# A change to a kernel

A Trainium2 kernel in raw Bass. Each change is traced through the code before it is run; then its result is given, and at the end why.

## The inputs

From the reference program:

~~~python
kernel_name = 'mk_xattn_ffn_d2_seqx_r8_beb0a2'
~~~

The reference program's inputs, by name, type and shape:

~~~text
x: float32 [16, 128, 256]
ctx_512: float32 [16, 128, 64]
L0_ffn_classifier_w: float32 [12, 256]
L0_ffn_e_score_correction_bias: float32 [12]
L0_ffn_gate_w: float32 [8, 128, 256]
L0_ffn_up_w: float32 [8, 128, 256]
L0_ffn_down_w: float32 [8, 256, 128]
L1_xattn_Wq: float32 [2048, 256]
L1_xattn_w_kc_q: float32 [16, 128, 192]
L1_xattn_w_kc_kv: float32 [16, 128, 64]
L1_xattn_W_qr: float32 [16, 192, 64]
L1_xattn_W_kr: float32 [16, 64, 64]
L1_xattn_Wo: float32 [256, 2048]
L1_ffn_w_gate: float32 [1024, 256]
L1_ffn_w_up: float32 [1024, 256]
L1_ffn_w_down: float32 [256, 1024]
~~~

## The kernel

This version passes the check below. Parts that the changes do not touch are left out, as marked.

~~~python
from contextlib import ExitStack
import concourse.bass as bass
import numpy as np
from concourse import mybir
F32 = mybir.dt.float32
F32R = mybir.dt.float32r
BF16 = mybir.dt.bfloat16
U32 = mybir.dt.uint32
ALU = mybir.AluOpType
ACT = mybir.ActivationFunctionType
AX = mybir.AxisListType
B, S, E = 16, 128, 256
# ... lines 13 to 15 left out
GROUPS = B // 4
PRODUCTS = ((0, 0), (0, 1), (1, 0))
KV, G, D = 8, 4, 8
# ... lines 19 to 23 left out
EXPERTS, ZERO, INTER = 8, 4, 128
# ... lines 25 to 29 left out
FFN, MX = 1024, 32
EXPONENT = 0x7F800000
SCALE_STEPS = 4
CHUNK, MX_STEPS = 3 * 128, SCALE_STEPS + 5
def wait(engine, semaphore, value):
    if isinstance(value, int) and value <= 0:
        return
    engine.wait_ge(semaphore, value)
def inside(n, count):
    return not isinstance(n, int) or 0 <= n < count
def spread(ap, axis, count):
    v = ap.unsqueeze(axis)
    shape = list(v.shape)
    shape[axis] = count
    return v.to_broadcast(shape)
def run_of(ap, j, count=4):
    return ap.rearrange("p (j b) s -> p j b s", b=count)[:, j, :, :]
def load_stage(nc, m, d):
    with ExitStack() as scope:
        sem = lambda name: scope.enter_context(nc.semaphore(name))
# ... lines 50 to 52 left out
        def _(sp):
# ... lines 54 to 61 left out
            sp.dma_start(m.wraw[:, 0:2048].rearrange("p (k n) -> p k n", k=HALVES), d["gate"]).then_inc(m.experts_loaded, 16)
# ... lines 63 to 92 left out
def reciprocal_deviation(pool, m, var_made, sequences=slice(0, B), before=0):
    pool.tensor_scalar(m.var[:, sequences], m.mv[:, sequences, 1], EPS, None, ALU.add).then_inc(var_made, 1)
# ... lines 95 to 97 left out
def grouped_attention(nc, m):
    scale = float(D) ** -0.5
    with ExitStack() as scope:
        sb = lambda name, shape, dt=F32: scope.enter_context(nc.sbuf_tensor(name, shape, dt))
        sem = lambda name: scope.enter_context(nc.semaphore(name))
# ... lines 103 to 112 left out
        bank = lambda k: m.bank(k)
# ... lines 114 to 127 left out
        def steps(engine, body, first=lambda: None, last=lambda: None):
# ... lines 129 to 141 left out
        def _(pe):
            def body(n, par):
                old = 1 - par
                if inside(n - 1, B):
                    pe.wait_ge(max_made, 8 * n)
                    wait(pe, q_kept_a, n + 1 if inside(n, B) else n)
                    for g in range(G):
                        t = pe.transpose(maxima_t[0:KV, g * S:(g + 1) * S], negmax[old][:, g, :], m.ident[:, :])
                    t.then_inc(max_turned, 1)
                for k in range(KV + 1):
                    if inside(n, B) and k < KV:
                        half, g = k // G, k % G
                        if k == 0:
                            pe.wait_ge(q_kept_a, n + 1)
                            pe.wait_ge(bd_made, 2 * n + 1)
                        if k == G:
                            pe.wait_ge(q_kept_v, n + 1)
                            pe.wait_ge(bd_made, 2 * n + 2)
                        wait(pe, max_made, 8 * n + k - 1)
                        pe.matmul(scores[k % 2], qt[par][0:QROWS, half, g, :],
                                  bd[par][0:QROWS, half, :, :].rearrange("p k t -> p (k t)"),
                                  start=True, stop=True).then_inc(scored, 1)
                    if k == 0 and inside(n - 2, B):
                        turn_output(n - 2, par)
                    if inside(n - 1, B) and k > 0:
                        half, j = (k - 1) // KV4, (k - 1) % KV4
                        if j == 0:
                            pe.wait_ge(max_kept[half], n)
                        wait(pe, exp_made, 8 * (n - 1) + k - 2)
                        pe.matmul(scores_t[(k - 1) % 2], bd[old][:, half, j, :],
                                  qt[old][:, half, :, :].rearrange("p g s -> p (g s)"),
                                  start=True, stop=True).then_inc(scored_t, 1)
                        if k > 1:
                            product(n - 1, old, k - 2)
                    if k == KV - 2 and inside(n + 1, B):
                        turn_queries(n + 1, old)
                if inside(n - 1, B):
                    product(n - 1, old, KV - 1)
# ... lines 180 to 205 left out
        def _(act):
            def body(n, par):
                old = 1 - par
                if inside(n - 2, B):
                    act.wait_ge(weighted, 8 * n - 8)
                    wait(act, out_turned, n - 2)
                    act.activation(osb[:, :], out_t[0:VCOLS, :], ACT.Copy).then_inc(out_kept, 1)
                if inside(n - 1, B):
                    act.wait_ge(max_turned, n)
                    keep_maxima(old, 0)
                if isinstance(n, int) and n < 2:
                    act.wait_ge(m.keys_loaded[0 if n < 1 else 1], 16)
                if isinstance(n, int) and n == -1:
                    round_keys(0)
                for k in range(KV):
                    if k == 3 and inside(n + 2, B):
                        round_keys(n + 2)
                    if inside(n - 1, B):
                        act.wait_ge(scored_t, 8 * (n - 1) + k + 1)
                        wait(act, weighted, 8 * (n - 1) + k - 1)
                        act.activation(pt[k % 2][:, :], scores_t[k % 2], ACT.Exp, scale=scale).then_inc(exp_made, 1)
                    if k == 1 and inside(n - 1, B):
                        keep_maxima(old, 1)
                    if k == 0 and inside(n + 1, B):
                        act.wait_ge(y_made, n + 2)
                        wait(act, q_turned, 2 * n)
                        act.activation(ysplit[old][:, :, 0:2, :].bitcast(F32R),
                                       spread(y[:, :].rearrange("s (a c) -> s a c", a=2 * G), 2, 2),
                                       ACT.Copy).then_inc(y_hi, 1)
                    if k == KV - 2 and inside(n + 1, B):
                        act.wait_ge(q_turned, 2 * n + 3)
                        wait(act, scored_t, 8 * (n - 1) + KV4)
                        act.activation(qt[old][0:QROWS, 0, :, :].rearrange("p g s -> p (g s)"), q_t[0][0:QROWS, :],
                                       ACT.Copy).then_inc(q_kept_a, 1)
            def round_keys(n):
                act.activation(m.kt[:, n, :, :], m.ktraw[:, n, :, :], ACT.Copy).then_inc(keys_hi, 1)
            def keep_maxima(par, half):
                act.activation(qt[par][QROWS:AROWS, half, :, :].rearrange("p g s -> p (g s)"), maxima_t[0:KV, :],
                               ACT.Copy).then_inc(max_kept[half], 1)
            steps(act, body)
        @block.vector
        def _(dve):
            def body(n, par):
                old = 1 - par
                if isinstance(n, int) and n == 1:
                    dve.wait_ge(m.var_made, 4)
                if isinstance(n, int) and n == -1:
                    split_keys(0)
                if inside(n + 1, B):
                    wait(dve, y_hi, n + 1)
                    wait(dve, y_split, n + 1)
                    dve.tensor_scalar(y[:, :], m.x[:, n + 1, :], m.mv[:, n + 1, 0:1], m.rstd[:, n + 1, :],
                                      ALU.subtract, ALU.mult).then_inc(y_made, 1)
                for k in range(KV):
                    if inside(n, B):
                        dve.wait_ge(scored, 8 * n + k + 1)
                        half, g = k // G, k % G
                        if k == 0:
                            wait(dve, max_turned, n - 1)
                        dve.tensor_reduce(negmax[par][:, g, half * KV4:(half + 1) * KV4],
                                          scores[k % 2].rearrange("s (k t) -> s k t", k=KV4),
                                          AX.X, ALU.max, negate=True).then_inc(max_made, 1)
                    if 1 <= k <= 4 and inside(n - 2, B):
                        finish(n - 2, k - 1)
                    if k == 5 and inside(n + 2, B):
                        split_keys(n + 2)
                    if k == 2 and inside(n + 1, B):
                        dve.wait_ge(y_hi, n + 2)
                        dve.wait_ge(y_made, n + 2)
                        dve.tensor_tensor(ysplit[old][:, :, 2, :], y[:, :].rearrange("s (a c) -> s a c", a=2 * G),
                                          ysplit[old][:, :, 0, :],
                                          ALU.subtract).then_inc(y_split, 1)
                if inside(n + 1, B):
                    dve.wait_ge(q_turned, 2 * n + 4)
                    wait(dve, scored_t, 8 * n)
                    dve.tensor_copy(qt[old][0:QROWS, 1, :, :].rearrange("p g s -> p (g s)"),
                                    q_t[1][0:QROWS, :]).then_inc(q_kept_v, 1)
# ... lines 283 to 290 left out
            def finish(n, part):
                o = out_s[:, 0:G * VCOLS].rearrange("s (g k d) -> s g k d", g=G, k=KV)
                if part == 0:
                    dve.wait_ge(out_turned, n + 1)
                    dve.reciprocal(rec[:, :, :], o[:, :, :, D]).then_inc(rec_made, 1)
                elif part == 1:
                    dve.wait_ge(rec_made, n + 1)
                    wait(dve, x_made, n)
                    dve.tensor_tensor(att[:, :, :, :], o[:, :, :, 0:D],
                                      spread(rec[:, :, :], 3, D), ALU.mult).then_inc(normed, 1)
                elif part == 2:
                    dve.wait_ge(normed, n + 1)
                    dve.tensor_tensor(m.x[:, n, :], m.x[:, n, :],
                                      att[:, :, :, :].rearrange("s g k d -> s (g k d)"), ALU.add).then_inc(x_made, 1)
# ... lines 305 to 310 left out
        def _(pool):
            def body(n, par):
                pool.wait_ge(keys_lo, n + 1)
                for half in range(2):
                    wait(pool, scored_t, 8 * (n - 2) + KV4 * (half + 1))
                    pause(half)
                    pool.tensor_tensor(bd[par][:, half, :, :], spread(m.kt[:, n, half, :].bitcast(F32), 1, KV4),
                                       m.diag[0:AROWS, half * KV4:(half + 1) * KV4].unsqueeze(2)
                                       .to_broadcast([AROWS, KV4, S]), ALU.mult).then_inc(bd_made, 1)
                wait(pool, weighted, 8 * (n - 1))
                flat = va[par][:, :, :].rearrange("s k c -> s (k c)")
                for k in range(KV):
                    c = k * (VCOLS + D + 1)
                    t = pool.tensor_copy(flat[:, c:c + D], m.c[:, n, k * D:(k + 1) * D])
                    if k == KV - 1:
                        t.then_inc(va_made, 1)
                if isinstance(n, int) and n == 0:
                    pool.wait_ge(m.stats_made, B)
                    reciprocal_deviation(pool, m, m.var_made, slice(4, B), 2)
                elif isinstance(n, int) and n == 1:
                    pool.wait_ge(m.experts_loaded, 64)
                    split_weights(0)
                    split_weights(1)
                else:
                    split_weights(n)
# ... lines 336 to 342 left out
            def pause(k):
                pool.tensor_tensor(m.pool_pause[:, k:k + 1], m.minus_half[:, 0:1], m.minus_half[:, 0:1], ALU.add)
# ... lines 345 to 366 left out
def turn_rows(nc, m, routes=False, start=None):
    with ExitStack() as scope:
        sb = lambda name, shape, dt=F32: scope.enter_context(nc.sbuf_tensor(name, shape, dt))
        sem = lambda name: scope.enter_context(nc.semaphore(name))
# ... lines 371 to 378 left out
        before = 0 if routes else PAIRS
        wait_buffer = lambda engine, used, n: wait(engine, used, before + n if n > 0 else 0)
# ... lines 381 to 412 left out
        def _(act):
            def keep_logits(j):
                act.wait_ge(logits_made, j + 1)
                act.activation(m.logits_t[:, j, :], logit_ps[j % 2], ACT.Copy).then_inc(logits_kept, 1)
            for n in range(PAIRS):
                act.wait_ge(y_turned, before + n + 1)
                act.activation(pair(0, n), y_ps[n % BUFFERS], ACT.Copy).then_inc(y_hi, 1)
# ... lines 420 to 425 left out
        def _(dve):
            def normalise(n):
                wait_buffer(dve, y_turned, n - BUFFERS + 1)
                for b in range(2):
                    dve.tensor_scalar(y[n % BUFFERS][:, b, :], m.x[:, 2 * n + b, :], m.mv[:, 2 * n + b, 0:1],
                                      m.rstd[:, 2 * n + b, :], ALU.subtract, ALU.mult).then_inc(y_made, 1)
# ... lines 432 to 454 left out
        then(dve.scalar_tensor_tensor(out=r.number[:, :, :], in0=mask[:, :, :], scalar=-2.0 * ROUTES,
                                      in1=spread(m.route_number[:, :], 1, B), op0=ALU.mult, op1=ALU.add))
# ... lines 457 to 462 left out
    then(dve.scalar_tensor_tensor(out=r.e[:, :, :], in0=r.e[:, :, :], scalar=TOP_SCALE, in1=r.first[:, :, :],
                                  op0=ALU.mult, op1=ALU.mult))
def routed_experts(nc, m, d):
    with ExitStack() as scope:
        sb = lambda name, shape, dt=F32: scope.enter_context(nc.sbuf_tensor(name, shape, dt))
        sem = lambda name: scope.enter_context(nc.semaphore(name))
        N = 4 * S
# ... lines 470 to 477 left out
        tanh = [sb(f"tanh{i}", [INTER, N]) for i in range(2)]
        gated = [sb(f"gated{i}", [INTER, N]) for i in range(2)]
# ... lines 480 to 485 left out
        scale, inverse = sb("mx_scale", [128, CHUNK // MX]), sb("mx_inverse", [128, CHUNK // MX])
        gate_ps, up_ps = [m.bank(0), m.bank(2)], [m.bank(1), m.bank(3)]
# ... lines 488 to 494 left out
        gate_made, up_made, tanh_made, gated_made, inner_made = (
            sem(n) for n in ("e_gate", "e_up", "e_tanh", "e_gated", "e_inner"))
        weight_spread, h_made, h_hi, h_lo, down_made = (sem(n) for n in ("e_weight", "e_h", "e_h_hi", "e_h_lo", "e_down"))
# ... lines 498 to 503 left out
        def steps(engine, step, routes=lambda: None):
# ... lines 505 to 531 left out
        def _(pe):
# ... lines 533 to 542 left out
            def step(u, j, x):
                par, old = x % 2, 1 - x % 2
                if inside(u, UNITS):
                    wait(pe, inner_made, u - 1)
                    wait(pe, h_made, u - 1)
# ... lines 548 to 554 left out
                if inside(u - 1, UNITS):
                    if not inside(u, UNITS):
                        pe.wait_ge(h_made, u - 1)
# ... lines 558 to 585 left out
        def _(act):
            def routes():
                for g in range(GROUPS):
                    act.wait_ge(w_turned, g + 1)
                    act.activation(weights_t[:, g, :], m.bank(6 + g % 2)[0:WROWS, :], ACT.Copy).then_inc(w_hi, 1)
            def step(u, j, x):
                par, old = x % 2, 1 - x % 2
                if inside(u, UNITS):
                    act.wait_ge(gate_made, u + 1)
                    wait(act, gated_made, u - 1)
                    act.activation(tanh[par][:, :], gate_ps[par], ACT.Tanh, scale=0.5).then_inc(tanh_made, 1)
                if inside(u - 1, UNITS):
                    act.wait_ge(h_made, u)
                    wait(act, down_made, u - 2)
                    act.activation(ht[old][:, 0, :], h[old][:, :], ACT.Copy).then_inc(h_hi, 1)
                if x % 2 == 0 and inside(u - 2, UNITS):
                    c = 4 * j + x // 2
                    act.wait_ge(mx_turned, c)
                    act.activation(m.wq[:, :, :].rearrange("p i (c n) -> p c i n", n=128)[:, c - 1, :, :],
                                   mx_ps.rearrange("p (i n) -> p i n", i=3), ACT.Copy).then_inc(mx_kept, 1)
# ... lines 606 to 609 left out
        def _(dve):
            count = [0]
            def then(instruction):
                count[0] += 1
                instruction.then_inc(route, 1)
                dve.wait_ge(route, count[0])
# ... lines 616 to 620 left out
            def step(u, j, x):
                par, old = x % 2, 1 - x % 2
                if inside(u, UNITS):
                    dve.wait_ge(tanh_made, u + 1)
                    wait(dve, inner_made, u - 1)
                    dve.scalar_tensor_tensor(out=gated[par][:, :], in0=tanh[par][:, :], scalar=1.0, in1=gate_ps[par],
                                             op0=ALU.add, op1=ALU.mult).then_inc(gated_made, 1)
                    dve.wait_ge(gated_made, u + 1)
                    dve.wait_ge(up_made, u + 1)
                    wait(dve, h_made, u - 1)
                    dve.scalar_tensor_tensor(out=inner[par][:, :], in0=gated[par][:, :], scalar=0.5, in1=up_ps[par],
                                             op0=ALU.mult, op1=ALU.mult).then_inc(inner_made, 1)
                if inside(u - 1, UNITS):
# ... lines 634 to 636 left out
                    dve.tensor_tensor(h[old][:, :], inner[old][:, :], weight_ps, ALU.mult).then_inc(h_made, 1)
# ... lines 638 to 641 left out
                if x == 1 and inside(j - 1, GROUPS):
# ... lines 643 to 647 left out
                    dve.tensor_tensor(group, group, down_ps, ALU.add).then_inc(x_made, 1)
# ... lines 649 to 653 left out
            def mx_then(instruction, c, k, before):
                instruction.then_inc(mx_step, 1)
                dve.wait_ge(mx_step, MX_STEPS * c + before + k)
            def block_powers(u, j, x):
# ... lines 658 to 661 left out
                then = lambda k, instruction: mx_then(instruction, c, k, 0)
                w = raw[buf][:, (x // 2) % 2, :]
                then(1, dve.tensor_reduce(scale[:, :], w.rearrange("p (n c) -> p n c", c=MX), AX.X, ALU.max,
                                          apply_absolute_value=True))
                block_scale(dve, then, scale[:, :], inverse[:, :], 1.0)
            def quantise(u, j, x):
                c, w = 4 * j + x // 2, raw[(x // 4) % 2][:, (x // 2) % 2, :]
                then = lambda k, instruction: mx_then(instruction, c, k, SCALE_STEPS)
# ... lines 670 to 675 left out
                then(4, dve.scalar_tensor_tensor(out=w, in0=power[:, :], scalar=-big, in1=shifted[:, :],
                                                 op0=ALU.mult, op1=ALU.add))
                then(5, dve.tensor_scalar(w, w, 6.0, -6.0, ALU.min, ALU.max))
            dve.wait_ge(logits_turned, 1)
            then(dve.tensor_reduce(r.total[:, :], logit_ps, AX.X, ALU.max))
            dve.tensor_tensor(r.biased[:, :, :], logit_ps, spread(r.total[:, :], 2, ROUTES), ALU.subtract).then_inc(centred, 1)
            dve.wait_ge(exp_made, 1)
            choose_routes(dve, m, r, then)
            dve.wait_ge(w_zero, 1)
            for rows in (0, LO):
                then(dve.tensor_copy(weights[:, :, rows:rows + EXPERTS], r.e[:, :, 0:EXPERTS]))
            then(dve.tensor_reduce(r.total[:, :], r.e[:, :, EXPERTS:], AX.X, ALU.add))
# ... lines 688 to 691 left out
        def _(pool):
            pool.memset(weights[:, :, :], 0.0).then_inc(w_zero, 1)
            pool.tensor_tensor(select[:, :, :], spread(m.ident[0:WROWS, 0:EXPERTS], 2, 128),
                               spread(m.ident[0:WROWS, LO:WROWS], 2, 128), ALU.add).then_inc(selected, 1)
            pool.wait_ge(route, ROUTE_STEPS)
            pool.tensor_tensor(factor[:, :, 0], r.total[:, :], m.rstd[:, :, 0], ALU.mult).then_inc(affine, 1)
            pool.wait_ge(affine, 1)
            pool.tensor_tensor(offset[:, :, 0], factor[:, :, 0], m.mv[:, :, 0], ALU.mult).then_inc(affine, 1)
            pool.wait_ge(affine, 2)
            pool.tensor_scalar(factor[:, :, 0], factor[:, :, 0], 1.0, None, ALU.add).then_inc(affine, 1)
            pool.wait_ge(affine, 3)
            def scale_x(j, x):
                group = run_of(m.x[:, :, :], j)
                if x == 3:
                    pool.tensor_tensor(group, group, run_of(factor[:, :, :], j).to_broadcast([S, 4, E]),
                                       ALU.mult).then_inc(affine, 1)
                else:
                    pool.tensor_tensor(group, group, run_of(offset[:, :, :], j).to_broadcast([S, 4, E]),
                                       ALU.subtract).then_inc(affine_made, 1)
            def step(u, j, x):
                old = 1 - x % 2
# ... lines 713 to 716 left out
                if inside(u - 1, UNITS):
                    pool.wait_ge(h_hi, u)
                    pool.tensor_tensor(ht[old][:, 1, :], h[old][:, :], ht[old][:, 0, :].bitcast(F32),
                                       ALU.subtract).then_inc(h_lo, 1)
                if inside(u, UNITS):
                    c, chunk = 4 * j + x // 2, raw[(x // 4) % 2][:, (x // 2) % 2, :].rearrange("p (n c) -> p n c", c=MX)
                    if x % 2 == 0:
                        pool.wait_ge(mx_step, MX_STEPS * c + SCALE_STEPS)
                        pool.tensor_tensor(chunk, chunk, spread(inverse[:, :], 2, MX), ALU.mult).then_inc(mx_divided, 1)
                    else:
                        pool.wait_ge(mx_step, MX_STEPS * (c + 1))
                        wait(pool, mx_turned, c - 1)
                        pool.tensor_tensor(quantised[(x // 2) % 2][:, :].rearrange("p (n c) -> p n c", c=MX), chunk,
                                           spread(scale[:, :], 2, MX), ALU.mult).then_inc(mx_made, 1)
# ... lines 731 to 739 left out
def rotate_context(pool, m, rotated, j, k):
    half = CE // 2
    kvr, kvs, c, keys = (run_of(v[:, :, :], j) for v in (m.kvr, m.kvs, m.c, m.keys))
    t, u = run_of(m.ctx_t[:, 0, :, :], j), run_of(m.ctx_t[:, 1, :, :], j)
    if k == 0:
        pool.wait_ge(m.rope_loaded, 96)
        pool.tensor_tensor(kvr, c, spread(m.kv_cos[:, :], 1, 4), ALU.mult)
        pool.tensor_tensor(kvs[:, :, 0:half], c[:, :, half:], spread(m.kv_sin[:, 0:half], 1, 4), ALU.mult)
        step = pool.tensor_tensor(kvs[:, :, half:], c[:, :, 0:half], spread(m.kv_sin[:, half:], 1, 4), ALU.mult)
    elif k == 1:
        step = pool.tensor_tensor(kvr, kvr, kvs, ALU.add)
    elif k == 2:
        step = pool.tensor_tensor(t, t, spread(m.kvt_cos[:, :], 1, 4), ALU.mult)
    elif k == 3:
        step = pool.tensor_tensor(u, u, spread(m.kvt_sin[:, :], 1, 4), ALU.mult)
    elif k == 4:
        step = pool.tensor_tensor(keys, t, u, ALU.add)
# ... lines 757 to 760 left out
def latent_attention(nc, m, d):
    with ExitStack() as scope:
        sb = lambda name, shape, dt=F32: scope.enter_context(nc.sbuf_tensor(name, shape, dt))
        sem = lambda name: scope.enter_context(nc.semaphore(name))
# ... lines 765 to 767 left out
        N = 4 * S
# ... lines 769 to 775 left out
        tile_ps, q_ps, s_ps = [m.bank(t) for t in range(TILES)], m.bank(3), [m.bank(4), m.bank(5)]
        pt_ps, ctx_ps, w_ps = [m.bank(6), m.bank(7)], m.bank(6), m.bank(7)
# ... lines 778 to 786 left out
        def steps(engine, step, prepare=lambda piece, i, par: None):
# ... lines 788 to 797 left out
            with engine.Fori(1, PAIRS // 2 - 1) as k:
# ... lines 799 to 805 left out
        def _(sp):
            with sp.Fori(1, PAIRS // 2) as k:
# ... lines 808 to 812 left out
        def _(pe):
            def prepare(piece, i, par):
# ... lines 815 to 818 left out
                if piece < 2:
# ... lines 820 to 824 left out
                    for head in range(2):
# ... lines 826 to 829 left out
                        t = pe.matmul(both[:, :, cut], wq,
                                      wide[:, head, E:E + width].rearrange("p (t c) -> p t c", t=2), start=True, stop=True)
                    t = pe.matmul(w_ps[:, 256:384], wq, wide[:, 1, E + width:E + CQ], start=True, stop=True)
                    t.then_inc(a_made, 1)
                elif piece == 2:
                    pe.wait_ge(a_lo, 2 * i + 2)
                    for head in range(2):
                        t = pe.matmul(w_ps[head * CE:(head + 1) * CE, 0:E], wide[:, head, E + CQ:E + CQ + CE],
                                      wide[:, head, E + CQ + CE:], start=True, stop=True)
# ... lines 839 to 906 left out
        def _(act):
            def prepare(piece, i, par):
                if piece < 2:
                    act.wait_ge(a_made, 2 * i + piece + 1)
                    act.activation(a[par][:, 0, piece, :], w_ps[:, 0:TILES * 128], ACT.Copy).then_inc(a_hi, 1)
                elif piece == 2:
                    act.wait_ge(c_made, i + 1)
                    act.activation(m.wc[:, 0, i, :], w_ps[:, 0:E], ACT.Copy).then_inc(c_hi, 1)
                else:
                    act.wait_ge(b_made, i + 1)
                    act.activation(b[par][:, :, :].rearrange("p k c -> p (k c)"), w_ps[:, 0:TILES * 128],
                                   ACT.Copy).then_inc(b_kept, 1)
            def step(n, i, j, par, extra):
# ... lines 920 to 929 left out
                if inside(n - 1, STEPS):
# ... lines 931 to 933 left out
                    act.activation(qs[:, :], q_ps, ACT.Copy).then_inc(qs_made, 1)
                if inside(n - 2, STEPS):
                    for head in range(2):
                        act.wait_ge(p_turned[head], n - 1)
                        wait(act, ctx_made, n - 2)
                        act.activation(pt[:, head, :], pt_ps[head], ACT.Copy).then_inc(p_kept[head], 1)
            steps(act, step, prepare)
        @block.vector
        def _(dve):
            def prepare(piece, i, par):
# ... lines 944 to 947 left out
                elif piece == 2:
                    dve.wait_ge(c_hi, i + 1)
                    dve.tensor_tensor(m.wc[:, 1, i, :], w_ps[:, 0:E], m.wc[:, 0, i, :].bitcast(F32),
                                      ALU.subtract).then_inc(c_lo, 1)
            def rotate_both(k):
                return dve.tensor_tensor(turned[:, 2 * k:2 * k + 2, :].rearrange("p t (b s) -> p t b s", b=4),
                                         spread(tile_ps[k].rearrange("p (b s) -> p b s", b=4), 1, 2),
                                         spread(m.rope[:, 2 * k:2 * k + 2, :], 2, 4), ALU.mult)
            def rotate(k, tile, table, out_rows=slice(0, 128), in_rows=slice(0, 128)):
                return dve.tensor_tensor(turned[out_rows, k, :].rearrange("p (b s) -> p b s", b=4),
                                         tile_ps[tile][in_rows, :].rearrange("p (b s) -> p b s", b=4),
                                         spread(m.rope[in_rows, table, :], 1, 4), ALU.mult)
            def invert(n, head):
                if inside(n - 2, STEPS):
                    dve.wait_ge(exp_made[head], n - 1)
                    wait(dve, normed[head], n - 2)
                    dve.reciprocal(inverse[:, head, :], total[:, head, :]).then_inc(inverted[head], 1)
            def step(n, i, j, par, extra):
                if inside(n - 2, STEPS):
                    for head in range(2):
                        dve.wait_ge(scored[head], n - 1)
                        wait(dve, exp_made[head], n - 2)
                        dve.tensor_reduce(negmax[:, head, :], s_ps[head].rearrange("s (b l) -> s b l", b=4),
                                          AX.X, ALU.max, negate=True).then_inc(max_made[head], 1)
# ... lines 972 to 992 left out
        def _(pool):
            def step(n, i, j, par, extra):
                if inside(n - 2, STEPS):
                    for head in range(2):
                        pool.wait_ge(inverted[head], n - 1)
                        pool.tensor_tensor(p[:, head, :, :], p[:, head, :, :], spread(inverse[:, head, :], 2, S),
                                           ALU.mult).then_inc(normed[head], 1)
                if inside(n, STEPS):
# ... lines 1001 to 1003 left out
                    pool.tensor_tensor(q[:, 0, :], turned[:, 0, :], turned[:, 2, :], ALU.add)
                    pool.tensor_tensor(q[:, 1, :], turned[:, 1, :], turned[:, 3, :], ALU.add).then_inc(q01_made, 1)
                    pool.wait_ge(tile_turned[2], n + 1)
                    pool.tensor_tensor(q[:, 2, :], turned[:, 4, :], turned[:, 5, :], ALU.add).then_inc(q2_made, 1)
            steps(pool, step)
def block_scale(dve, then, scale, inverse, unit):
    then(2, dve.tensor_scalar(scale.bitcast(U32), scale.bitcast(U32), EXPONENT, None, ALU.bitwise_and))
    then(3, dve.tensor_scalar(scale, scale, 0.25 / unit, 2.0 ** -122 / unit, ALU.mult, ALU.max))
    then(4, dve.reciprocal(inverse, scale))
# ... lines 1013 to 1019 stand in the diff
        sem = lambda name: scope.enter_context(nc.semaphore(name))
        PAIRS = HEADS // 2
        XB, HB = E // MX, FFN // MX
        cs = [sb(f"cs{i}", [128, 2, PAIRS, S], F32R) for i in range(4)]
        parts, mv = sb("f_parts", [S, 4, 6]), sb("f_mv", [S, 4, 2])
        var, rstd = sb("f_var", [S, 4]), sb("f_rstd", [S, 4, 1])
        y, y8 = sb("f_y", [S, 4, E]), sb("f_y8", [S, 4, E], F8)
# ... lines 1027 to 1038 stand in the diff
        gate_ps, up_ps = [m.ps[:, 0, :], m.ps[:, 2, :]], [m.ps[:, 1, :], m.ps[:, 3, :]]
        proj_ps = [m.ps[:, 4 + i, :].rearrange("s (b e) -> s b e", b=2) for i in range(2)]
        down_ps = [m.ps[:, 4 + i, 0:E] for i in range(2)]
        y_ps, h_ps = m.ps16[:, 0, :], m.ps16[:, 1, :]
        blocks = lambda v: v.rearrange("p (n c) -> p n c", c=MX)
        flat = lambda v: v[:, :, :].rearrange("p b e -> p (b e)")
        cs_hi, cs_lo, projected, x_mid, parts_made, stats_made, var_made = (
# ... lines 1046 to 1053 stand in the diff
        block = scope.enter_context(nc.Block())
        def project_steps(engine, body):
            body(0)
            body(1)
            with engine.Fori(2, GROUPS) as j:
# ... lines 1059 to 1071 stand in the diff
                sp.wait_ge(x_made, n + 1)
                sp.dma_start(out[:, n, :], m.x[:, n, :]).then_inc(m.stored, 16)
            with sp.Fori(0, B) as n:
                store(n)
            sp.wait_ge(m.stored, 16 * B)
        @block.tensor
        def _(pe):
            def project(j):
                if inside(j, GROUPS):
                    for s in range(4):
# ... lines 1082 to 1091 left out
                        t.then_inc(projected, 1)
                        if s == 1 and inside(j - 2, GROUPS):
                            turn_rows(j - 2)
                elif inside(j - 2, GROUPS):
                    turn_rows(j - 2)
            def turn_rows(j):
                pe.wait_ge(yq_made, j + 1)
                wait(pe, yq_kept, j)
                for s in range(4):
                    for k in range(HALVES):
# ... lines 1102 to 1109 stand in the diff
                    pe.wait_ge(yq_kept, 1 if n < 2 else GROUPS)
                if inside(n, B):
                    for half in range(2):
                        wait(pe, h_made[half], n)
                        for i, (bank, made) in enumerate(((gate_ps[half], gate_made[half]), (up_ps[half], up_made[half]))):
                            for k in range(HALVES):
                                c = k * FFN + half * 512
                                t = pe.matmul(bank, yqt[:, n, k * S:(k + 1) * S], m.wq[:, i, c:c + 512],
                                              start=(k == 0), stop=(k == 1))
                            t.then_inc(made, 1)
                if inside(n - 3, B):
                    pe.wait_ge(hq_kept, n - 2)
                    wait(pe, x_made, n - 4)
                    pe.matmul(down_ps[old], m.ident[:, :], m.x[:, n - 3, :], start=True, stop=False)
                    for k in range(FFN // 128):
                        t = pe.matmul(down_ps[old], hqt[old][:, k * S:(k + 1) * S], m.wq[:, 2, k * E:(k + 1) * E],
                                      start=False, stop=(k == FFN // 128 - 1))
                    t.then_inc(down_made, 1)
                if inside(n - 2, B):
                    pe.wait_ge(hq_made, n - 1)
                    wait(pe, hq_kept, n - 2)
                    for k in range(FFN // 128):
                        t = pe.transpose(h_ps[:, k * S:(k + 1) * S], hq[par][:, k * 128:(k + 1) * 128], m.ident16[:, :])
                    t.then_inc(hq_turned, 1)
            project_steps(pe, project)
            pe.wait_ge(x_mid, 2 * GROUPS)
            steps(pe, body)
        @block.scalar
        def _(act):
            def project(j):
                if inside(j, GROUPS):
                    for s in range(4):
                        n = 4 * j + s
                        wait(act, projected, n - 3)
                        act.activation(cs[s][:, 0, :, :], m.ctxt[:, :, :].rearrange("p k (b s) -> p b k s", s=S)[:, n, :, :],
                                       ACT.Copy).then_inc(cs_hi, 1)
                        if s == 3 and inside(j - 2, GROUPS):
                            keep_rows(j - 2)
                elif inside(j - 2, GROUPS):
                    keep_rows(j - 2)
            def keep_rows(j):
# ... lines 1151 to 1168 stand in the diff
            project_steps(act, project)
            steps(act, body)
        @block.vector
        def _(dve):
            def project(j):
                if inside(j - 1, GROUPS):
                    normalise(j - 1)
                if inside(j, GROUPS):
                    add(j, 0)
                    add(j, 1)
                    wait(dve, y_made, 4 * j)
                    wait(dve, var_made, 2 * j)
                    carry(dve, m)
# ... lines 1182 to 1186 left out
            def add(j, i):
                dve.wait_ge(projected, 4 * j + 2 * i + 2)
                pair = m.x[:, :, :].rearrange("p (n b) e -> p n b e", b=2)[:, 2 * j + i, :, :]
                dve.tensor_tensor(pair, pair, proj_ps[i], ALU.add).then_inc(x_mid, 1)
                dve.wait_ge(x_mid, 2 * j + i + 1)
                wait(dve, stats_made, 4 * j)
                carry(dve, m)
# ... lines 1194 to 1196 left out
            def normalise(j):
# ... lines 1198 to 1200 left out
                for s in range(4):
                    dve.tensor_scalar(y[:, s, :].rearrange("s (k g d) -> s g k d", k=KV, g=G),
                                      m.x[:, 4 * j + s, :].rearrange("s (g k d) -> s g k d", k=KV, g=G),
                                      mv[:, s, 0:1], rstd[:, s, :], ALU.subtract, ALU.mult).then_inc(y_made, 1)
                dve.wait_ge(y_made, 4 * j + 4)
                wait(dve, yq_made, j)
                scales(y_step, j, yscale, yinverse, flat(y))
            def quantise(j):
                wait(dve, yc_made, j)
                carry(dve, m)
                dve.tensor_tensor(blocks(flat(y8)), blocks(flat(y)), spread(yinverse[:, :], 2, MX),
                                  ALU.mult, saturate=False).then_inc(y8_made, 1)
                dve.wait_ge(y8_made, j + 1)
                carry(dve, m)
                dve.tensor_scalar(flat(yc), flat(y8), 7.5 * UNIT, -7.5 * UNIT, ALU.min, ALU.max).then_inc(yc_made, 1)
                dve.wait_ge(yc_made, j + 1)
                wait(dve, yq_turned, j)
                dve.tensor_tensor(blocks(flat(yq)), blocks(flat(yc)), spread(yscale[:, :], 2, MX),
                                  ALU.mult).then_inc(yq_made, 1)
            def scales(semaphore, n, scale, inverse, data):
                def then(k, instruction):
                    instruction.then_inc(semaphore, 1)
# ... lines 1223 to 1258 stand in the diff
        def _(pool):
            def pause():
                pool.tensor_tensor(m.pool_pause[:, 0:1], m.minus_half[:, 0:1], m.minus_half[:, 0:1], ALU.add)
            def project(j):
                for s in range(4):
                    if s == (3 if inside(j, GROUPS) else 0) and inside(j - 1, GROUPS):
                        deviations(j - 1)
                    if inside(j, GROUPS):
                        n = 4 * j + s
                        pool.wait_ge(cs_hi, n + 1)
                        pool.tensor_tensor(cs[s][:, 1, :, :],
                                           m.ctxt[:, :, :].rearrange("p k (b s) -> p b k s", s=S)[:, n, :, :],
                                           cs[s][:, 0, :, :].bitcast(F32), ALU.subtract).then_inc(cs_lo, 1)
            def deviations(j):
                pool.wait_ge(stats_made, 4 * j + 4)
                wait(pool, y_made, 4 * j)
# ... lines 1275 to 1293 stand in the diff
    def __init__(self, nc, scope):
        sb = lambda name, shape, dt=F32: scope.enter_context(nc.sbuf_tensor(name, shape, dt))
        self.x = sb("x", [S, B, E])
        self.ident = sb("ident", [128, 128])
        self.diag = sb("diag", [AROWS, KV])
        self.parts = sb("parts", [S, B, 6])
        self.mv = sb("mv", [S, B, 2])
        self.var = sb("var", [S, B])
        self.rstd = sb("rstd", [S, B, 1])
        self.minus_half = sb("minus_half", [S, B])
# ... lines 1304 to 1307 left out
        sem = lambda name: scope.enter_context(nc.semaphore(name))
# ... lines 1309 to 1320 left out
        self.pause, self.pool_pause, self.eps = sb("pause", [S, 1]), sb("pool_pause", [S, 3]), sb("eps", [S, 1])
        self.ident16 = sb("ident16", [128, 128], BF16)
        self.wq = sb("wq", [128, 3, 2048], BF16)
        self.ps = scope.enter_context(nc.psum_tensor("ps", [128, 6, 512], F32))
        self.ps16 = scope.enter_context(nc.psum_tensor("ps16", [128, 2, 1024], BF16))
    def bank(self, k):
        return self.ps[:, k, :] if k < 6 else self.ps16[:, k - 6, :].bitcast(F32)
def program(nc, d, out):
    with ExitStack() as scope:
# ... lines 1330 to 1347 left out
        m.wc = scope.enter_context(nc.sbuf_tensor("wc", [128, 2, HEADS // 2, E], F32R))
        m.ctxt = scope.enter_context(nc.sbuf_tensor("ctxt", [128, HEADS // 2, B * S], F32))
        with ExitStack() as latent:
            m.yt = latent.enter_context(nc.sbuf_tensor("yt_all", [128, 2, HALVES, B, S], F32R))
            sb = lambda name, shape: latent.enter_context(nc.sbuf_tensor(name, shape, F32))
            m.wide = [sb(f"wide{i}", [KDIM, 2, E + CQ + CE + E]) for i in range(2)]
# ... lines 1354 to 1363 left out
    return (np.repeat(f(angle.astype(np.float64)).astype(np.float32), 2, axis=1) for f in (np.sin, np.cos))
# ... lines 1365 to 1369 left out
    for half in range(2):
# ... lines 1371 to 1390 left out
def laid_out(inputs):
# ... lines 1392 to 1396 left out
    for name in ("gate", "up"):
# ... lines 1398 to 1403 left out
    wq = grouped(heads("Wq"), 1).reshape(HEADS, KDIM, E)
    wo = grouped(heads("Wo"), 0).reshape(E, HEADS, KDIM).transpose(1, 2, 0)
# ... lines 1406 to 1412 left out
    for half in range(2):
# ... lines 1414 to 1423 left out
    for name in ("gate", "up", "down"):
# ... lines 1425 to 1431 left out
def kernel(**inputs):
# ... lines 1433 to 1439 left out
    out = nc.dram_tensor("out", (S, B, E), F32, kind="ExternalOutput").ap()
# ... lines 1441 to 1443 left out
~~~

## The check

Each version is built for the chip and then run in the instruction-level simulator with its race detector on. The run must end, and the outputs must be finite and agree with the reference within bounds. A version can fail by a data race, a semaphore race, a deadlock, NaN or inf, wrong values, a read of memory that it has not written, or a refusal by the build. The simulator fills memory that was never written with NaN and refuses most reads of bytes that still belong to an earlier tile.

## Change 1, to the kernel above

~~~diff
--- before.py
+++ after.py
@@ -1013,7 +1013,7 @@
 def carry(dve, m):
     dve.memset(m.pause[:, :], 0.0)
 def feed_forward(nc, m, out):
-    UNIT = 2.0 ** -6
+    UNIT, CLIP = 2.0 ** -6, 2.0 ** 11
     F8 = mybir.dt.float8e4
     with ExitStack() as scope:
         sb = lambda name, shape, dt=F32: scope.enter_context(nc.sbuf_tensor(name, shape, dt))
@@ -1027,12 +1027,12 @@
         yc, yq = sb("f_yc", [S, 4, E], BF16), sb("f_yq", [S, 4, E], BF16)
         yscale, yinverse = sb("f_yscale", [S, 4 * XB]), sb("f_yinverse", [S, 4 * XB])
         yqt = sb("f_yqt", [128, B, HALVES * S], BF16)
-        tanh = [sb(f"f_tanh{i}", [S, 512]) for i in range(2)]
         gated = [sb(f"f_gated{i}", [S, 512]) for i in range(2)]
         h = [sb(f"f_h{i}", [S, FFN]) for i in range(2)]
         h8 = [sb(f"f_h8{i}", [S, FFN], F8) for i in range(2)]
-        hc = [sb(f"f_hc{i}", [S, FFN], BF16) for i in range(2)]
-        hscale = [sb(f"f_hscale{i}", [S, HB]) for i in range(2)]
+        hc = [sb(f"f_hc{i}", [S, FFN], F8) for i in range(2)]
+        hscale = [sb(f"f_hscale{i}", [S, HB]) for i in range(4)]
+        hmax = [m.bank(6)[:, i * HB:(i + 1) * HB] for i in range(2)]
         hinverse = [sb(f"f_hinverse{i}", [S, HB]) for i in range(2)]
         hq = [sb(f"f_hq{i}", [S, FFN], BF16) for i in range(2)]
         hqt = [sb(f"f_hqt{i}", [128, FFN], BF16) for i in range(2)]
@@ -1046,8 +1046,8 @@
             sem(n) for n in ("f_cs_hi", "f_cs_lo", "f_projected", "f_x_mid", "f_parts_made", "f_stats_made", "f_var_made"))
         y_made, y_step, y8_made, yc_made, yq_made, yq_turned, yq_kept = (
             sem(f"f_{n}") for n in ("y_made", "y_step", "y8_made", "yc_made", "yq_made", "yq_turned", "yq_kept"))
-        gate_made, up_made, tanh_made, gated_made, h_made = (
-            [sem(f"f_{n}{i}") for i in range(2)] for n in ("gate_made", "up_made", "tanh_made", "gated_made", "h_made"))
+        gate_made, up_made, gated_made, h_made = (
+            [sem(f"f_{n}{i}") for i in range(2)] for n in ("gate_made", "up_made", "gated_made", "h_made"))
         h_step, h8_made, hc_made, hq_made, hq_turned, hq_kept = (
             sem(n) for n in ("f_h_step", "f_h8_made", "f_hc_made", "f_hq_made", "f_hq_turned", "f_hq_kept"))
         down_made, x_made = sem("f_down_made"), sem("f_x_made")
@@ -1059,13 +1059,8 @@
                 body(j)
             body(GROUPS)
         def steps(engine, body):
-            for n in range(6):
-                body(n, n % 2)
-            with engine.Fori(3, B // 2) as i:
-                body(2 * i, 0)
-                body(2 * i + 1, 1)
-            for n in range(B, B + 5):
-                body(n, n % 2)
+            for n in range(B + 6):
+                body(n, n % 4)
         @block.sync
         def _(sp):
             def store(n):
@@ -1102,8 +1097,8 @@
                         t = pe.transpose(y_ps[:, (s * HALVES + k) * S:(s * HALVES + k + 1) * S],
                                          yq[:, s, k * 128:(k + 1) * 128], m.ident16[:, :])
                 t.then_inc(yq_turned, 1)
-            def body(n, par):
-                old = 1 - par
+            def body(n, place):
+                par, old = place % 2, 1 - place % 2
                 if isinstance(n, int) and n == 1:
                     turn_rows(GROUPS - 1)
                 if isinstance(n, int) and n < 3:
@@ -1151,18 +1146,23 @@
                 act.wait_ge(yq_turned, j + 1)
                 act.activation(yqt[:, :, :].rearrange("p (j b) s -> p j (b s)", b=4)[:, j, :], y_ps,
                                ACT.Copy).then_inc(yq_kept, 1)
-            def body(n, par):
+            def body(n, place):
+                par, old = place % 2, 1 - place % 2
                 if isinstance(n, int) and n == 1:
                     keep_rows(GROUPS - 1)
                 if inside(n, B):
                     for half in range(2):
                         act.wait_ge(gate_made[half], n + 1)
-                        wait(act, gated_made[half], n)
-                        act.activation(tanh[half][:, :], gate_ps[half], ACT.Tanh, scale=0.5).then_inc(tanh_made[half], 1)
+                        wait(act, h_made[half], n)
+                        act.activation(gated[half][:, :], gate_ps[half], ACT.Silu).then_inc(gated_made[half], 1)
+                if inside(n - 1, B):
+                    act.wait_ge(h8_made, n)
+                    wait(act, hq_made, n - 2)
+                    act.activation(hc[old][:, :], h8[old][:, :], ACT.Copy, scale=CLIP, saturate=True).then_inc(hc_made, 1)
                 if inside(n - 2, B):
                     act.wait_ge(hq_turned, n - 1)
                     wait(act, down_made, n - 3)
-                    act.activation(hqt[par][:, :], h_ps, ACT.Copy).then_inc(hq_kept, 1)
+                    act.activation(hqt[par][:, :], h_ps, ACT.Copy, scale=1.0 / CLIP).then_inc(hq_kept, 1)
                 if inside(n - 4, B):
                     act.wait_ge(down_made, n - 3)
                     act.activation(m.x[:, n - 4, :], down_ps[par], ACT.Copy).then_inc(x_made, 1)
@@ -1223,36 +1223,33 @@
                     dve.wait_ge(semaphore, SCALE_STEPS * n + k)
                 then(1, dve.tensor_reduce(scale[:, :], blocks(data), AX.X, ALU.max, apply_absolute_value=True))
                 block_scale(dve, then, scale[:, :], inverse[:, :], UNIT)
-            def gate(n, par, half):
-                dve.wait_ge(tanh_made[half], n + 1)
-                wait(dve, h_made[half], n)
-                dve.scalar_tensor_tensor(out=gated[half][:, :], in0=tanh[half][:, :], scalar=1.0, in1=gate_ps[half],
-                                         op0=ALU.add, op1=ALU.mult).then_inc(gated_made[half], 1)
             def combine(n, par, half):
                 dve.wait_ge(gated_made[half], n + 1)
                 dve.wait_ge(up_made[half], n + 1)
                 wait(dve, h8_made, n - 1)
-                dve.scalar_tensor_tensor(out=h[par][:, half * 512:(half + 1) * 512], in0=gated[half][:, :], scalar=0.5,
-                                         in1=up_ps[half], op0=ALU.mult, op1=ALU.mult).then_inc(h_made[half], 1)
-            def body(n, par):
-                old = 1 - par
-                if inside(n, B):
-                    gate(n, par, 0)
-                    gate(n, par, 1)
+                dve.tensor_tensor(h[par][:, half * 512:(half + 1) * 512], gated[half][:, :], up_ps[half],
+                                  ALU.mult).then_inc(h_made[half], 1)
+            def scales_of_h(n, place):
+                def then(k, instruction):
+                    instruction.then_inc(h_step, 1)
+                    dve.wait_ge(h_step, SCALE_STEPS * n + k)
+                par = place % 2
+                if n == 0:
+                    dve.wait_ge(yq_kept, GROUPS)
+                then(1, dve.tensor_reduce(hmax[par], blocks(h[par][:, :]), AX.X, ALU.max, apply_absolute_value=True))
+                then(2, dve.tensor_scalar(hmax[par].bitcast(U32), hmax[par].bitcast(U32), EXPONENT, None, ALU.bitwise_and))
+                wait(dve, hq_made, n - 3)
+                then(3, dve.tensor_scalar(hscale[place][:, :], hmax[par], 0.25 / UNIT, 2.0 ** -122 / UNIT,
+                                          ALU.mult, ALU.max))
+                then(4, dve.reciprocal(hinverse[par][:, :], hscale[place][:, :]))
+            def body(n, place):
+                par = place % 2
                 if inside(n, B):
                     combine(n, par, 0)
                     combine(n, par, 1)
-                if inside(n - 1, B):
-                    dve.wait_ge(h8_made, n)
-                    wait(dve, hq_made, n - 2)
-                    carry(dve, m)
-                    dve.tensor_scalar(hc[old][:, :], h8[old][:, :], 7.5 * UNIT, -7.5 * UNIT,
-                                      ALU.min, ALU.max).then_inc(hc_made, 1)
-                if inside(n, B):
                     dve.wait_ge(h_made[0], n + 1)
                     dve.wait_ge(h_made[1], n + 1)
-                    wait(dve, hq_made, n - 1)
-                    scales(h_step, n, hscale[par], hinverse[par], h[par][:, :])
+                    scales_of_h(n, place)
             project_steps(dve, project)
             steps(dve, body)
         @block.gpsimd
@@ -1275,19 +1272,18 @@
                 pool.tensor_tensor(var[:, :], mv[:, :, 1], m.eps[:, 0:1].to_broadcast([S, 4]), ALU.add).then_inc(var_made, 1)
                 pool.wait_ge(var_made, 2 * j + 1)
                 pool.tensor_tensor(rstd[:, :, 0], var[:, :], m.minus_half[:, 0:4], ALU.pow).then_inc(var_made, 1)
-            def body(n, par):
-                old = 1 - par
+            def body(n, place):
+                par, old = place % 2, 1 - place % 2
+                if inside(n, B):
+                    pool.wait_ge(h_step, SCALE_STEPS * (n + 1))
+                    wait(pool, hc_made, n - 1)
+                    pool.tensor_tensor(blocks(h8[par][:, :]), blocks(h[par][:, :]), spread(hinverse[par][:, :], 2, MX),
+                                       ALU.mult, saturate=False).then_inc(h8_made, 1)
                 if inside(n - 1, B):
                     pool.wait_ge(hc_made, n)
                     wait(pool, hq_turned, n - 2)
-                    pool.tensor_tensor(blocks(hq[old][:, :]), blocks(hc[old][:, :]), spread(hscale[old][:, :], 2, MX),
-                                       ALU.mult).then_inc(hq_made, 1)
-                if inside(n, B):
-                    pool.wait_ge(h_step, SCALE_STEPS * (n + 1))
-                    wait(pool, hc_made, n - 1)
-                    pause()
-                    pool.tensor_tensor(blocks(h8[par][:, :]), blocks(h[par][:, :]), spread(hinverse[par][:, :], 2, MX),
-                                       ALU.mult, saturate=False).then_inc(h8_made, 1)
+                    pool.tensor_tensor(blocks(hq[old][:, :]), blocks(hc[old][:, :]),
+                                       spread(hscale[(place - 1) % 4][:, :], 2, MX), ALU.mult).then_inc(hq_made, 1)
             project_steps(pool, project)
             steps(pool, body)
 class Memory:
~~~

### Trace

1. The diff, in order.
- `CLIP = 2.0 ** 11` is added.
- `tanh` goes. `hc` becomes F8, `hscale` gets four slots, and `hmax` is two 32-column fp32 windows in `m.bank(6)`.
- The `tanh_made` semaphores go.
- `steps` is fully unrolled over n = 0..B+5, passing `n % 4`.
- PE derives `par, old` from `place`.
- ACT: Tanh becomes Silu into `gated`, the F8 clip copy is added, and the `hqt` copy gains `scale=1.0 / CLIP`.
- DVE: `gate` and the clip go, `combine` becomes a product, and `scales_of_h` works in PSUM.
- Pool: h8 comes before hq, `pause()` goes, and `hscale[(place - 1) % 4]` is read.

2. Trip count. The old loop ran 0..5, then i = 3..7 giving 6..15, then 16..20. The new loop runs 0..21. The latest guard is ACT's `inside(n - 4, B)`, last true at n = 19. `place % 2` equals n % 2, so the old slot parities hold. The n == 1 and n < 3 branches still fire once each, and body 21 is empty.

3. Does `hmax` collide with `y_ps`? Bank 6 is `m.ps16[:, 0, :]`, which is `y_ps`. The last transposes into it are `turn_rows(GROUPS - 1)`, at PE body 1. ACT reads them in `keep_rows(GROUPS - 1)`, which increments `yq_kept` to 4. DVE runs `dve.wait_ge(yq_kept, GROUPS)` at n == 0, before its first reduce into `hmax[0]`. Both PE's writes and ACT's reads lie before that count. Later PE transposes use `h_ps`, bank 7. Afterwards only DVE touches bank 6, so the PSUM skill page's rule of one engine per bank × quadrant is kept.

4. Can that wait hang? DVE at n = 0 has done `combine(0)`. ACT body 0 needs `gate_made` at 1. PE body 0 gives it after `yq_kept` 1, an event of the projection phase, and its `h_made` wait is 0. ACT body 1 calls `keep_rows` first, and PE body 1 calls `turn_rows` first, needing `yq_made` 4. The call of `quantise` for group 3 is in left-out, unchanged lines of `project`, ahead of `steps`. Nothing in ACT or PE between body 0 and those calls needs `h_step`. No cycle.

5. `hmax` legality and hazards. It is fp32 or U32 on write, as PSUM requires of VectorE, and each instruction has one PSUM tensor input. Reduce, mask and scale each wait for `SCALE_STEPS * n + k` before the next runs, so no same-engine stale read remains. At n = 2, `hmax[0]` is rewritten after `h_step` reached 8. The reduce writes the window before any read.

6. Gate path. ACT reads `gate_ps[half]` and writes `gated[half]` after `wait(act, h_made[half], n)`. At n = 1 that is count 1, the end of combine(0), the previous reader of `gated`. PE rewrites gate and up banks after `h_made[half]` n. That follows combine(n-1), which waited for `gated_made` n, so ACT's read is covered as well. Removing DVE's `tanh_made` wait loses nothing, since DVE no longer reads `gate_ps`. `combine` has one PSUM input, `up_ps`, and waits for `up_made`. `0.5 * gate * (1 + tanh(gate/2))` equals silu, so dropping 0.5 is consistent.

7. `h` and `hinverse`. Combine(n) rewrites `h[par]` after `h8_made` n-1, meaning h8(n-2) is finished. At n = 2 that is count 1, h8(0). The same wait covers `hinverse[par]`, read by that same instruction. Both halves are waited for by `h_made` before the reduce.

8. `hscale`. Step n writes slot n % 4, and its last reader was hq(n-4), the (n-3)th increment. `wait(dve, hq_made, n - 3)` is exact: at n = 4, count 1. Pool at body n reads slot (n-1) % 4. Its `h_step` wait for 4(n+1) in the same body covers the write; at n = 16 the wait for 64 in body 15 did. For place 0, (0-1) % 4 is 3, as intended.

9. `h8`, `hc`, `hq`.
- Pool h8(n) waits `hc_made` n-1: at n = 2, hc(0) has left `h8[0]`.
- ACT hc(n-1) waits `h8_made` n for data and `hq_made` n-2 for the slot. At n = 3, `hc[0]` was read by hq(0), count 1.
- Pool hq(n-1) waits `hc_made` n, and `hq_turned` n-2 for the slot: at n = 3, count 1, the transpose of hq(0).

The Pool pair h8(n), hq(n-1) shares no bytes, so the GPSIMD page's lack of a barrier between Pool instructions does not bite. The removed `pause()` wrote only `pool_pause`; every wait around it remains.

10. Does the new Pool order close a cycle? h8(n) needs DVE step n, which needs ACT's gated(n), first in ACT body n but for `keep_rows` at n = 1, and PE gates(n), which from n = 3 on need only `h_made` n (before that also the `yq_kept` waits and, at n = 1, `turn_rows`). ACT then waits `h8_made` n from Pool body n-1. ACT `hq_turned` n-1 needs PE body n with `hq_made` n-1, also from Pool body n-1. PE's down(n-3) needs `hq_kept` n-2, from ACT body n-1. DVE needs `hq_made` n-3, from Pool body n-2. All edges point to earlier or already placed work. Tail n = 16: Pool hq(15) needs `hc_made` 16, made by ACT body 16. This drains.

11. Is the clip still 7.5? Scale is P·0.25/UNIT, so |h·inverse| is below 8·UNIT = 0.125 and may round to 0.125. Times 2^11, 7.5·UNIT becomes 240 and 0.125 becomes 256. `saturate=True` into F8 must give 240, which needs a largest finite value of 240; the Trainium skill does not say. The constant 2^11 fits that value exactly. The smallest step, UNIT/8, becomes 4, so smaller codes stay exact after a power-of-two scaling. `hq` is then 2^11 too large in bf16, without rounding change, and `scale=1.0 / CLIP` removes it before the down matmul. The residual matmul with `m.ident` does not pass through it.

12. Operands. Silu is among ScalarE's functions on the skill page. Pool operands are all SBUF. Semaphores changed here each have one incrementing engine: `hc_made` and `gated_made` move wholly to ACT. SBUF shrinks: tanh frees 4 KiB and hc 2 KiB, against 256 bytes added.

13. Forecast. The riskiest new access is `hmax` in the bank of `y_ps`, closed by `dve.wait_ge(yq_kept, GROUPS)`. What remains is acceptance of `saturate=True` on an activation and the F8 ceiling of 240. No printed line opposes either, so a pass is expected.

Verdict before the run: it passes the check (chance of passing: 80 in 100).

### Result

The version passed the check. It also gave the right result on a Trainium2 chip.

## Why change 1 passed

A near version failed with a data race:

~~~text
PsumBankConflict: PSUM bank conflict (core 0): PE WRITE(ps) and the earlier DVE READ(ps) both use PSUM bank 4, partitions 0-31, and nothing orders them: the earlier instruction is DVE instruction #1123 and engine PE is only synchronized with DVE instructions through #1120.
[cut]
~~~

From that version to this one:

~~~diff
--- before.py
+++ after.py
@@ -1033,5 +1033,5 @@
         hc = [sb(f"f_hc{i}", [S, FFN], F8) for i in range(2)]
         hscale = [sb(f"f_hscale{i}", [S, HB]) for i in range(4)]
-        hmax = [m.ps[:, 4 + i, E:E + HB] for i in range(2)]
+        hmax = [m.bank(6)[:, i * HB:(i + 1) * HB] for i in range(2)]
         hinverse = [sb(f"f_hinverse{i}", [S, HB]) for i in range(2)]
         hq = [sb(f"f_hq{i}", [S, FFN], BF16) for i in range(2)]
@@ -1235,4 +1235,6 @@
                     dve.wait_ge(h_step, SCALE_STEPS * n + k)
                 par = place % 2
+                if n == 0:
+                    dve.wait_ge(yq_kept, GROUPS)
                 then(1, dve.tensor_reduce(hmax[par], blocks(h[par][:, :]), AX.X, ALU.max, apply_absolute_value=True))
                 then(2, dve.tensor_scalar(hmax[par].bitcast(U32), hmax[par].bitcast(U32), EXPONENT, None, ALU.bitwise_and))
~~~

The weakest place was the PSUM home of `hmax`. The version puts it in `m.bank(6)`, the bank of `y_ps = m.ps16[:, 0, :]`. Its last other users are PE's `turn_rows(GROUPS - 1)` and ACT's `keep_rows(GROUPS - 1)`, which brings `yq_kept` to `GROUPS`. `dve.wait_ge(yq_kept, GROUPS)` at `n == 0` puts DVE's first reduce after both. Later PE transposes write `h_ps = m.ps16[:, 1, :]`, bank 7, so bank 6 is DVE's alone.

The near version had `hmax = [m.ps[:, 4 + i, E:E + HB] for i in range(2)]`. Those columns are disjoint from `down_ps = [m.ps[:, 4 + i, 0:E] ...]` but share banks 4 and 5. PE's `down_ps` matmuls wait for `hq_kept` and `x_made`, which do not follow DVE's current `hmax` read. The message says so: PE write and DVE read, bank 4, PE synchronized with DVE only through #1120, the read being #1123. The pair is likely a `down_ps[0]` matmul and an instruction of `scales_of_h` reading `hmax[0]`.

The rule is the PSUM skill page's: two engines are kept apart by bank × quadrant, not by address. The message applies the same rule.

The trace in hindsight. Step 3 decided it: it named bank 6, its earlier PE and ACT users, and the `yq_kept` wait that closes them; step 4 showed that this wait does not hang. Step 1 says of `steps` "fully unrolled over n = 0..B+5", which recounts to 0..21, as step 2 has it. Three details are false, and none changes the verdict. Step 2 says that the `n < 3` branch fires once, but it fires at n = 0, 1 and 2. Step 5 gives each `hmax` instruction one PSUM tensor input, but the reduce reads only `h`, in SBUF. Step 10 takes `hq_made` n-3 from Pool body n-2, but hq(n-4) is made in Pool body n-3, which is earlier still. Step 4 rested on the left-out call of `quantise`, and said so. Step 11 left open whether the F8 ceiling is 240, and step 13 whether `saturate=True` is accepted on an activation. The build and the correct result, in the simulator and on the chip, settle the acceptance and show values within the bounds; neither run isolates the ceiling itself.

To carry over. When a change moves scratch data into spare PSUM columns, list every engine that touches that bank and quadrant, whatever the columns, and find the wait that orders each of them against the new accesses.
